# A change to a kernel

A Trainium2 kernel in raw Bass. Each change is traced through the code before it is run; then its result is given, and at the end why.

## The inputs

The reference program's inputs, by name, type and shape:

~~~text
L0_attn_x: float32 [2, 2048, 256]
L0_attn_Wq: float32 [256, 256]
L0_attn_bq: float32 [256]
L0_attn_Wk: float32 [256, 256]
L0_attn_bk: float32 [256]
L0_attn_Wv: float32 [256, 256]
L0_attn_bv: float32 [256]
L0_attn_Wo: float32 [256, 256]
L0_attn_bo: float32 [256]
L0_ffn_w1: float32 [8, 256, 128]
L0_ffn_b1: float32 [8, 128]
L0_ffn_w2: float32 [8, 128, 256]
L0_ffn_b2: float32 [8, 256]
L0_ffn_centroids: float32 [8, 256]
L0_ffn_w_route: float32 [8, 256]
L0_c: float32 [2, 256]
L0_wmod: float32 [256, 1536]
~~~

## The kernel

This version passes the check below. Parts that the changes do not touch are left out, as marked.

~~~python
import math
import concourse.bass as bass
from concourse import mybir
from contextlib import ExitStack
F32 = mybir.dt.float32
F32R = mybir.dt.float32r
ALU = mybir.AluOpType
ACT = mybir.ActivationFunctionType
AXX = mybir.AxisListType.X
P = 128
LN_EPS = 1e-5
DEN_EPS = 1e-6
# ... lines 13 to 16 left out
        self.it, self.h, self.n_units, self.per_batch = it, h, n_units, per_batch
    def plus(self, d):
        k = self.h + d
        return Unit(self.it + k // 2 if k // 2 else self.it, k % 2, self.n_units, self.per_batch)
    def __bool__(self):
        return not isinstance(self.it, int) or 0 <= 2 * self.it + self.h < self.n_units
    def nth(self, i):
        return isinstance(self.it, int) and 2 * self.it + self.h == i
    def count(self, n=1, c=0):
        return self.it * (2 * n) + (self.h * n + c)
    def tile(self, t):
        return self.it * 4 + (2 * self.h + t)
    def batch(self):
        return self.it // (self.per_batch // 2)
def wait(eng, sem, value):
    if isinstance(value, int) and value <= 0:
        return
    eng.wait_ge(sem, value)
HALVES = (0, 64)
# ... lines 36 to 38 left out
def adaln_block(nc, x, wqkvT, rows, cols, woT, w1, w2, b2, cT, wmod, out):
    S, E = x.shape
    B = cT.shape[1]
    NE, _, HID = w1.shape
    NC = E // P
    NT = S // P
    NU = NT // 2
    UPB = NU // B
    D = 16
    NH = E // D
# ... lines 49 to 51 left out
    with ctx:
        def sb(name, shape, dt=F32):
            return ctx.enter_context(nc.sbuf_tensor(name, shape, dt))
        def skip(name, n_bytes):
            sb(name, [P, n_bytes // 4])
        def sem(name):
            return ctx.enter_context(nc.semaphore(name))
        def unit(u):
            return Unit(u // 2, u % 2, NU, UPB)
        def pipeline(eng, step, start, loop_from, loop_to, stop=NU):
            for u in range(start, loop_from):
                step(unit(u))
            with eng.Fori(loop_from // 2, loop_to // 2) as it:
                for h in range(2):
                    step(Unit(it, h, NU, UPB))
            for u in range(loop_to, stop):
                step(unit(u))
        x_sb = sb("x_sb", [P, NT, E])
        q_sb = sb("q_sb", [P, NT, E])
# ... lines 71 to 73 left out
        head_mask = sb("head_mask", [P, P])
        minus_half = sb("minus_half", [P, NE])
# ... lines 76 to 80 left out
        c_wide = sb("c_wide", [P, NC, 32])
        c_silu = c_wide[:, :, 0:B]
        skip("ahead_of_early", 32)
# ... lines 84 to 100 stand in the diff
        qz_hi = sb("qz_hi", [P, NC, E], F32R)
# ... lines 102 to 105 left out
        setup_f = g_bc[:, :, :, :].rearrange("p s j n -> p (s j n)")
# ... lines 107 to 114 stand in the diff
        cols_sb = sb("cols_sb", [P, NC * 2 * NE + NC + NE])
        route_raw = cols_sb[:, 0:NC * 2 * NE].rearrange("p (c n) -> p c n", c=NC)
        bv_sb = cols_sb[:, NC * 2 * NE:NC * 2 * NE + NC]
# ... lines 118 to 129 left out
        route_r = sb("route_r", [P, NC, 4 * NE], F32R)
# ... lines 131 to 143 stand in the diff
        tr_lo = sb("tr_lo", [P, 3, NC, 2 * P], F32R)
# ... lines 145 to 152 stand in the diff
        z = sb("z", [P, 2, NH])
# ... lines 154 to 165 left out
        bank = [ctx.enter_context(nc.psum_tensor(f"bank{i}", [P, 512], F32)) for i in range(8)]
# ... lines 167 to 169 left out
        xn = bank[7][:, :].rearrange("p (t e) -> p t e", t=2)
        lgT = bank[1][0:4 * NE, 0:2 * P]
        lg = bank[1][:, 2 * P:2 * P + 8 * NE].rearrange("p (t k) -> p t k", t=2)
# ... lines 173 to 179 stand in the diff
        const_step = sem("const_step"); const_ready = sem("const_ready")
        c_exp_ready = sem("c_exp_ready"); silu_step = sem("silu_step"); silu_ready = sem("silu_ready")
# ... lines 182 to 189 stand in the diff
        w_hi_done = sem("w_hi_done"); w_hi_end = sem("w_hi_end"); w_ready = sem("w_ready")
        a_bo = sem("a_bo")
# ... lines 192 to 199 stand in the diff
        o_hi = sem("o_hi"); o_lo = sem("o_lo"); o_y = sem("o_y"); o_x1 = sem("o_x1")
        e_st = sem("e_st"); e_stats = sem("e_stats"); e_eps = sem("e_eps"); e_pow = sem("e_pow")
        e_rstd = sem("e_rstd"); e_xn = sem("e_xn"); e_xc = sem("e_xc")
        e_h = sem("e_h"); e_sq = sem("e_sq"); e_n2 = sem("e_n2"); e_rn = sem("e_rn")
        e_tp = sem("e_tp"); e_hi = sem("e_hi"); e_lo = sem("e_lo")
# ... lines 205 to 212 left out
        def wait_alone(eng, met, on, value):
            wait(eng, on, value)
            if not isinstance(value, int):
                eng.sem_inc(met, 1)
# ... lines 217 to 230 left out
        def weight_rows(i, part):
# ... lines 232 to 237 stand in the diff
            return 0 if u.h else 2
# ... lines 239 to 243 left out
        def _(sp):
# ... lines 245 to 250 left out
            def load_wmod(k):
                cols_k = slice(k * 2 * E, (k + 1) * 2 * E)
                sp.dma_start(wmod_sb[:, :, cols_k], wmod_chunks[:, :, cols_k]).then_inc(d_wmod[k], 16)
# ... lines 254 to 260 stand in the diff
            load_x(1, 0)
            load_x(1, 1)
            sp.dma_start(w1_raw[:, 0, :, :], w1[:, 0:P, :].rearrange("e p j -> p e j")).then_inc(d_w, 16)
# ... lines 264 to 272 left out
            sp.dma_start(mod_row[:, :, 4, :], mod_dram[:, 4, :].partition_broadcast(P)).then_inc(bo_got, 16)
            sp.wait_ge(modrow_step, 5)
            for g, k in enumerate(MOD_ROWS):
# ... lines 276 to 281 stand in the diff
            def store(u):
                wait(sp, e_y, u.count(1, 1))
                sp.dma_start(out_tiles[:, bass.ds(u.tile(0), 2), :],
                             x_sb[:, bass.ds(u.tile(0), 2), :]).then_inc(y_out[u.h], 16)
# ... lines 286 to 311 left out
        def _(pool):
            gp = nc.gpsimd
# ... lines 314 to 321 left out
            gp.affine_select(out=heads, in_=heads, compare_op=ALU.is_ge, fill=0.0,
                             base=0, pattern=[[-D, P // D], [0, D]], channel_multiplier=1).then_inc(const_step, 1)
            pool.wait_ge(const_step, 4)
            gp.affine_select(out=heads, in_=heads, compare_op=ALU.is_ge, fill=0.0,
# ... lines 326 to 349 stand in the diff
                b = u.batch()
                wait(pool, a_fm, u.count(2, 2))
                wait_alone(pool, met_g, a_kst, u.count(1, 1))
                gp.tensor_tensor(k_sum[:, b, :, :], k_sum[:, b, :, :], k_sb[:, u.h, :, :], ALU.add).then_inc(a_kst, 1)
            def add_bo(u):
                wait_alone(pool, met_g, a_xn, u.count(1, 1))
                xt = x_sb[:, bass.ds(u.tile(0), 2), :]
                gp.tensor_tensor(xt, xt, of_batch(mod_row[:, :, 4, :], u.batch()).to_broadcast([P, 2, E]), ALU.add)\
                  .then_inc(a_bo, 1)
# ... lines 359 to 366 stand in the diff
                    add_ksum(u.plus(-1))
                if u.nth(UPB + 2):
                    pool.wait_ge(f_ksrow, 1)
                    gp.memset(prod[:, :, D:D + 1], DEN_EPS)
                    make_prod(unit(0))
                if u.nth(UPB + 3):
                    make_qz(unit(0))
                    make_prod(unit(1))
                if u.nth(UPB + 4):
                    make_qz(unit(1))
                if u.nth(UPB + 6):
                    make_prod(unit(2))
                if u.nth(2):
                    pool.wait_ge(bo_got, 16)
                if u.plus(-2) and not any(u.nth(j) for j in range(UPB + 2, NU)):
                    add_bo(u.plus(-2))
# ... lines 383 to 393 left out
            def make_qz(u):
# ... lines 395 to 398 left out
                z4 = z[:, :, :].rearrange("p t (h o) -> p (t h) o", o=1).to_broadcast([P, 2 * NH, D])
                gp.tensor_tensor(n4, q4, z4, ALU.mult).then_inc(o_qz, 1)
# ... lines 401 to 407 stand in the diff
                gp.tensor_scalar(h_n2[:, u.h, :], h_n2[:, u.h, :], NORM_EPS2, None, ALU.max).then_inc(e_n2, 1)
# ... lines 409 to 472 left out
            def normalise_centroids():
                pool.wait_ge(cent_n2_ready, 1)
                gp.tensor_tensor(cent_rn[:, :], cent_n2[:, :], minus_half[:, :], ALU.pow).then_inc(cent_ready, 1)
            step_a(u0)
# ... lines 477 to 483 stand in the diff
            pipeline(gp, step_e, -1, 6, NU - 6)
        @block.scalar
        def _(act):
            ac = nc.scalar
# ... lines 488 to 492 left out
            small = [(bo_raw, rows[0, 2 * E:3 * E].partition_broadcast(B)), (cols_sb[:, :], cols), (b2_raw, b2[0:NE, :])]
            assert len(small) == N_SMALL
# ... lines 495 to 505 stand in the diff
                wait(act, a_lo, u.count(1, -1))
                tp = bank[5][:, :].rearrange(chunks, c=NC)
                for c in range(NC):
                    last = ac.activation(tr_f[:, u.h, c, :], tp[:, c, :], ACT.Identity,
                                         bias=of_batch(mod_col[:, c, :], b), scale=of_batch(mod_col[:, 2 + c, :], b))
# ... lines 511 to 517 stand in the diff
                act.wait_ge(d_w, 48)
                ac.activation(weight_rows(i, 0), w_raw[:, i:i + 1, :], ACT.Copy).then_inc(w_hi_end, 1)
            def negative_part(u, t):
                wait(act, a_qk, u.count(2, t + 1))
                ac.activation(e_sb[:, t, :], bank[2 + t][:, :], ACT.Relu, scale=-1.0).then_inc(a_neg, 1)
# ... lines 523 to 533 stand in the diff
            def hi_o(u):
# ... lines 535 to 537 left out
            def normalise_e(u):
# ... lines 539 to 541 left out
                if u.nth(7):
                    act.wait_ge(f_ready, B)
# ... lines 544 to 555 stand in the diff
            def square(u):
# ... lines 557 to 568 stand in the diff
                    cast_activations(u.plus(1))
                exp_qk(u, 0)
                if u.nth(NU - 1):
                    square(unit(0))
                    hi_e(unit(0))
                negative_part(u, 1)
                exp_qk(u, 1)
                if u.nth(UPB + 6):
                    normalise_e(unit(0))
                if u.nth(UPB + 6):
                    hi_o(unit(1))
                if u.plus(2):
# ... lines 581 to 587 stand in the diff
            normalise(u0)
            act.wait_ge(zero_rows, 1)
# ... lines 590 to 607 left out
            def gelu(u, p):
                wait(act, e_f1, u.count(NP, p + 1))
                for j in range(2):
                    e = 2 * p + j
                    half = bank[2 + p][:, 2 * P * j:2 * P * (j + 1)]
# ... lines 613 to 618 left out
            def step_e(u):
                if u and not u.nth(0):
# ... lines 621 to 626 stand in the diff
# ... lines 627 to 652 left out
                if u:
# ... lines 654 to 660 stand in the diff
            te = nc.tensor
            def mm3(out_ap, l_hi, l_lo, r_hi, r_lo, start, stop, shared=False):
                te.matmul(out_ap, l_hi, r_hi, start=start, stop=False, skip_group_check=shared)
                te.matmul(out_ap, l_hi, r_lo, start=False, stop=False, skip_group_check=shared)
                return te.matmul(out_ap, l_lo, r_hi, start=False, stop=stop, skip_group_check=shared)
            def transposes(of, to):
                dst = to[:, :].rearrange(chunks, c=NC)
                for c in range(NC):
                    for t in range(2):
                        last = te.transpose(dst[:, c, t * P:(t + 1) * P], of[:, t, c * P:(c + 1) * P],
                                            ident[:, :])
                return last
# ... lines 673 to 679 stand in the diff
                    wait(pe, a_lo, u.count(1, 1))
                tok = slice(t * P, (t + 1) * P)
# ... lines 682 to 713 stand in the diff
                    attend(unit(1))
                    tp_e(unit(0))
                if u.plus(1) and not u.nth(0):
# ... lines 717 to 722 stand in the diff
                    tp_o(unit(0))
                if u.nth(UPB + 6):
                    tp_o(unit(1))
                qk(u, 1)
                if u.nth(0):
# ... lines 728 to 738 stand in the diff
                te.matmul(bank[3][:, 0:E], b2_r[:, 0:P], b2_r[:, :], start=True, stop=True)
            pe.wait_ge(d_wmod[0], 16)
# ... lines 741 to 748 left out
            for _ in range(WARM[1]):
                last = te.matmul(bank[3][:, 0:E], b2_r[:, 0:P], b2_r[:, :], start=True, stop=True)
            last.then_inc(warm_done, 1)
# ... lines 752 to 764 stand in the diff
# ... lines 765 to 788 left out
            def attend(u):
# ... lines 790 to 795 left out
                for t in range(2):
                    tok = slice(t * P, (t + 1) * P)
# ... lines 798 to 802 left out
            def tp_e(u):
# ... lines 804 to 810 stand in the diff
# ... lines 811 to 867 left out
            def fill(to, n):
                for _ in range(n):
                    te.matmul(to[:, 0:E], ones_r[:, :], b2_r[:, :], start=True, stop=True)
            def step_e(u):
                early = u.nth(0) or u.nth(1)
                if u and not early:
# ... lines 874 to 880 stand in the diff
# ... lines 881 to 893 left out
                if u and not early:
# ... lines 895 to 906 stand in the diff
                if u.nth(-1):
                    fill(bank[6], 7)
# ... lines 909 to 913 left out
                if u:
# ... lines 915 to 921 stand in the diff
            pipeline(te, step_e, -1, 6, NU - 4)
# ... lines 923 to 925 left out
        def _(dve):
            ve = nc.vector
            TT = ve.tensor_tensor
            ve.memset(b2_r[:, :].bitcast(F32), 0.0).then_inc(zero_first, 1)
            for rows in (bqk_r[:, :], gT_r[:, :, :], g_nat[:, :, :]):
# ... lines 931 to 950 stand in the diff
            ve.tensor_scalar(c_den[:, :, :], c_exp[:, :, :], 1.0, None, ALU.add).then_inc(silu_step, 1)
            dve.wait_ge(silu_step, 1)
            ve.reciprocal(c_rec[:, :, :], c_den[:, :, :]).then_inc(silu_step, 1)
# ... lines 954 to 964 stand in the diff
            ve.tensor_copy(mod_col[:, 0:2, :], mc[:, 0:2, :])
            ve.tensor_scalar(mod_col[:, 2:4, :], mc[:, 2:4, :], 1.0, None, ALU.add).then_inc(modcol_ready, 1)
# ... lines 967 to 976 stand in the diff
            dve.wait_ge(bqk_step, 2)
            TT(bqk_r[32:33, :], bqk_raw[32:33, :], bqk_t[32:33, :].bitcast(F32), ALU.subtract).then_inc(bqk_ready, 1)
# ... lines 979 to 999 left out
            def mod_rows():
# ... lines 1001 to 1003 left out
                for g in (2, 3):
                    rows = slice(32 * g, 32 * g + B)
# ... lines 1006 to 1017 left out
            def feature_map(u, t):
                h = u.h
                wait(dve, a_exp, u.count(2, t + 1))
                if t == 0:
                    wait(dve, a_kv, u.count(1, -1))
                    wait(dve, a_kst, u.count(1, 0))
                ve.scalar_tensor_tensor(q_sb[:, u.tile(t), :], bank[2 + t][:, 0:E], 1.0, e_sb[:, t, 0:E],
# ... lines 1025 to 1036 stand in the diff
                    dve.wait_ge(d_w, 48)
# ... lines 1038 to 1045 left out
            def keep_ksum(b, sums):
                dve.wait_ge(f_ksum, b + 1)
# ... lines 1048 to 1068 stand in the diff
                by_chunk = product[:, :].rearrange(chunks, c=NC)
                TT(by_chunk, by_chunk, mod_row[:, b:b + 1, 0, :].to_broadcast([P, NC, E]), ALU.mult).then_inc(f_m_read, 1)
# ... lines 1071 to 1084 left out
            def add_attention(u):
                wait(dve, o_y, u.count(1, 1))
                wait(dve, a_bo, u.count(1, 1))
                xt = x_sb[:, bass.ds(u.tile(0), 2), :]
                TT(xt, xt, bank[0][:, :].rearrange("p (t e) -> p t e", t=2), ALU.add).then_inc(o_x1, 1)
# ... lines 1090 to 1096 stand in the diff
                shift_b, cb = (of_batch(mod_row[:, :, k, :], b).to_broadcast([P, 2, E]) for k in (1, 2))
                TT(xn, xn, cb, ALU.mult).then_inc(e_xc, 1)
# ... lines 1099 to 1105 stand in the diff
                TT(tr_lo[:, h, :, :].rearrange("p c n -> p (c n)"), norm_bank(u)[:, :],
                   tr_hi[:, h, :, :].rearrange("p c n -> p (c n)").bitcast(F32), ALU.subtract).then_inc(e_lo, 1)
# ... lines 1108 to 1176 left out
            def step_e(u):
                if u.nth(0):
                    gate(u, 0)
                    gate(u, 1)
                    keep_ksum(1, bank[6][:, 0:E])
                if u.plus(1):
# ... lines 1183 to 1189 stand in the diff
                    denominators(u.plus(4))
# ... lines 1191 to 1232 left out
                    place_kv(1)
# ... lines 1234 to 1241 stand in the diff
                    denominators(unit(1))
                if u.nth(NU - 1):
                    denominators(unit(2))
                if not u.nth(0) and not u.nth(1):
                    split_weights(u)
                if u.nth(NU - 1):
                    dve.wait_ge(w_ready, NU)
                if u.plus(1) and not cast_late(u.plus(1)):
                    split_a(u.plus(1))
                feature_map(u, 0)
                if u.nth(NU - 1):
                    lo_e(unit(0))
                    add_attention(unit(1))
                feature_map(u, 1)
                if u.nth(0) or u.nth(1):
# ... lines 1257 to 1267 stand in the diff
                    lo_m(0, bank[1])
                    lo_o(unit(0))
                if u.nth(UPB + 5):
                    add_attention(unit(0))
                    stats_e(unit(0))
# ... lines 1273 to 1280 stand in the diff
            mod_rows()
            bias_o()
# ... lines 1283 to 1290 stand in the diff
                dve.wait_ge(last_f2, t + 1)
                TT(y_g[:, t, :], sums(unit(NU - 1), t), mod_row[:, B - 1, 3, :], ALU.mult).then_inc(last_scaled, 1)
# ... lines 1293 to 1295 left out
def kernel(**inputs):
# ... lines 1297 to 1300 left out
    B, S, E = a["attn_x"].shape
# ... lines 1302 to 1324 left out
~~~

## The check

Each version is built for the chip and then run in the instruction-level simulator with its race detector on. The run must end, and the outputs must be finite and agree with the reference within bounds. A version can fail by a data race, a semaphore race, a deadlock, NaN or inf, wrong values, a read of memory that it has not written, or a refusal by the build. The simulator fills memory that was never written with NaN and refuses most reads of bytes that still belong to an earlier tile.

## Change 1, to the kernel above

~~~diff
--- before.py
+++ after.py
@@ -84,17 +84,21 @@
         early = sb("early", [P, NC * 6 * E])
         wmod_sb = early[:, :].rearrange("p (c n) -> p c n", c=NC)
         qz = early[:, 0:2 * E].rearrange("p (t e) -> p t e", t=2)
-        kv_b = early[:, 4 * E:4 * E + P].rearrange("p (c n) -> p c n", c=NC)
+        wv_sb = early[:, 2 * E:4 * E].rearrange("p (c n) -> p c n", c=NC)
+        kv_b = early[:, 4 * E:5 * E].rearrange("p (c n) -> p c n", c=NC)
         kv_m = early[:, 5 * E:6 * E].rearrange("p (c n) -> p c n", c=NC)
-        prod = early[:, 6 * E:6 * E + 2 * NH * (D + 1)].rearrange("p (k d) -> p k d", d=D + 1)
+        n_prod = 2 * NH * (D + 1)
+        prod = early[:, 6 * E:6 * E + n_prod].rearrange("p (k d) -> p k d", d=D + 1)
+        xk_sb = early[:, 6 * E + n_prod:6 * E + n_prod + NC * NC * (P + 1)].rearrange(
+            "p (c k n) -> p c k n", c=NC, k=NC)
         mod_col = sb("mod_col", [P, 4, B])
         mod_row = sb("mod_row", [P, B, 5, E])
         hid_pair = sb("hid_pair", [P, 2, NP * 4 * P], F32R)
         hid_hi, hid_lo = (hid_pair[:, i, :].rearrange("p (s j n) -> p s j n", s=NP, j=2) for i in range(2))
         setup_r = hid_pair[:, :, :].rearrange("p i n -> p (i n)")
-        n_qkv = NC * 3 * E
-        wqkv_hi, wqkv_lo = (setup_r[:, i * n_qkv:(i + 1) * n_qkv].rearrange("p (c n) -> p c n", c=NC) for i in range(2))
-        wqkv_raw = q_sb[:, 0:NC * 3, :].rearrange("p (c k) e -> p c (k e)", c=NC)
+        n_qk = NC * 2 * E
+        wqk_hi, wqk_lo = (setup_r[:, i * n_qk:(i + 1) * n_qk].rearrange("p (c n) -> p c n", c=NC) for i in range(2))
+        wqk_raw = q_sb[:, 0:NC * 2, :].rearrange("p (c k) e -> p c (k e)", c=NC)
         m_hi = sb("m_hi", [P, B, NC, E], F32R)
         m_lo = sb("m_lo", [P, B, NC, E], F32R)
         skip("ahead_of_qz", 64)
@@ -107,8 +111,8 @@
         bqk_raw, bo_raw = setup_f[0:33, 0:2 * E], setup_f[0:B, 2 * E:3 * E]
         b2_raw = setup_f[0:NE, 3 * E:4 * E]
         mod_of = setup_f[:, 4 * E:5 * E]
-        bqk_t = setup_r[0:33, 2 * n_qkv:2 * n_qkv + 2 * E]
-        b2_t = setup_r[0:NE, 2 * n_qkv + 2 * E:2 * n_qkv + 3 * E]
+        bqk_t = setup_r[0:33, 2 * n_qk:2 * n_qk + 2 * E]
+        b2_t = setup_r[0:NE, 2 * n_qk + 2 * E:2 * n_qk + 3 * E]
         gate_sign, gate_abs, gate_size = (q_sb[0:64, 8 + k, :] for k in range(3))
         skip("ahead_of_bqk", 128)
         bqk_r = sb("bqk_r", [P, 2 * E], F32R)
@@ -131,13 +135,15 @@
         cent_sq = sb("cent_sq", [P, NC, NE])
         cent_n2 = sb("cent_n2", [P, NE])
         cent_rn = sb("cent_rn", [P, NE])
-        stats = sb("stats", [P, 4, 2, 6])
-        mv = sb("mv", [P, 4, 2, 2])
-        var_eps = sb("var_eps", [P, 4, 2])
-        neg_mean = sb("neg_mean", [P, 4, 2])
-        rstd = sb("rstd", [P, 4, 2])
-        neg_mr = sb("neg_mr", [P, 4, 2])
-        nat = sb("nat", [P, 2, 2, E])
+        SLOTS = 4
+        stats = sb("stats", [P, SLOTS + 2, 2, 6])
+        mv = sb("mv", [P, SLOTS + 2, 2, 2])
+        var_eps = sb("var_eps", [P, SLOTS + 2, 2])
+        neg_mean = sb("neg_mean", [P, SLOTS + 2, 2])
+        rstd = sb("rstd", [P, SLOTS + 2, 2])
+        neg_mr = sb("neg_mr", [P, SLOTS + 2, 2])
+        nat = sb("nat", [P, SLOTS, 2, E])
+        nat_e = sb("nat_e", [P, 2, E])
         tr_f = sb("tr_f", [P, 2, NC, 2 * P])
         skip("ahead_of_tr", 192)
         tr_hi = sb("tr_hi", [P, 3, NC, 2 * P], F32R)
@@ -145,8 +151,7 @@
         e_sb = sb("e_sb", [P, 2, 2 * E])
         k_sb = sb("k_sb", [P, 2, 2, E])
         y_g = k_sb[:, 1, :, :]
-        v_sb = sb("v_sb", [P, 2, 2, E])
-        kv_acc = sb("kv_acc", [P, B, NC, 64])
+        bv_all = sb("bv_all", [P, NC])
         ksum_row = sb("ksum_row", [P, B, E])
         ga_bo = ksum_row[0:B, 0, :]
         den = sb("den", [P, 2, NH])
@@ -173,7 +178,7 @@
         scratch = bank[1][:, 2 * P + 8 * NE:]
         logit, second_of, g_sel = (
             scratch[:, 2 * i * NE:2 * (i + 1) * NE].rearrange("p (t e) -> p t e", t=2) for i in range(3))
-        d_c = sem("d_c"); d_wmod = [sem(f"d_wmod{k}") for k in range(3)]; d_qkv = [sem(f"d_qkv{c}") for c in range(NC)]
+        d_c = sem("d_c"); d_wmod = [sem(f"d_wmod{k}") for k in range(3)]; d_qk = [sem(f"d_qk{c}") for c in range(NC)]
         d_wo = sem("d_wo"); d_w = sem("d_w"); d_small = sem("d_small"); d_bias = sem("d_bias")
         x_in = [sem(f"x_in{h}") for h in range(2)]
         y_out = [sem(f"y_out{h}") for h in range(2)]
@@ -182,8 +187,8 @@
         modcol_done = sem("modcol_done"); modcol_ready = sem("modcol_ready")
         modrow_done = sem("modrow_done"); modrow_step = sem("modrow_step"); modrow_read = sem("modrow_read")
         bo_ready = sem("bo_ready"); bo_put = sem("bo_put"); bo_got = sem("bo_got"); mod_put = sem("mod_put"); mod_got = sem("mod_got")
-        qkv_step = sem("qkv_step"); qkv_ready = sem("qkv_ready")
-        zero_rows = sem("zero_rows"); zero_first = sem("zero_first"); warm_done = sem("warm_done"); ones_ready = sem("ones_ready")
+        qk_step = sem("qk_step"); qk_ready = sem("qk_ready")
+        zero_rows = sem("zero_rows"); wide_ready = sem("wide_ready"); d_wv = sem("d_wv"); zero_first = sem("zero_first"); warm_done = sem("warm_done"); ones_ready = sem("ones_ready")
         cent_done = sem("cent_done"); cent_n2_ready = sem("cent_n2_ready"); cent_ready = sem("cent_ready")
         cent_sq_ready = sem("cent_sq_ready"); route_step = sem("route_step"); route_ready = sem("route_ready")
         b2_split = sem("b2_split"); b2_ready = sem("b2_ready")
@@ -192,8 +197,8 @@
         bqk_step = sem("bqk_step"); bqk_ready = sem("bqk_ready")
         a_st = sem("a_st"); a_eps = sem("a_eps"); a_stats = sem("a_stats"); a_pow = sem("a_pow"); a_rstd = sem("a_rstd")
         a_xn = sem("a_xn"); a_tp = sem("a_tp"); a_hf = sem("a_hf"); a_hi = sem("a_hi"); a_hi_end = sem("a_hi_end"); a_lo = sem("a_lo")
-        a_qk = sem("a_qk"); a_v = sem("a_v"); a_exp = sem("a_exp"); a_vs = sem("a_vs"); a_neg = sem("a_neg")
-        a_fm = sem("a_fm"); a_kst = sem("a_kst"); a_kv = sem("a_kv"); a_acc = sem("a_acc")
+        a_qk = sem("a_qk"); a_exp = sem("a_exp"); a_neg = sem("a_neg")
+        a_fm = sem("a_fm"); a_kst = sem("a_kst"); a_kv = sem("a_kv"); f_acc = sem("f_acc"); f_shift = sem("f_shift"); f_kvt = sem("f_kvt"); f_bv = sem("f_bv")
         f_ksum = sem("f_ksum"); f_ksrow = sem("f_ksrow"); f_step = sem("f_step"); f_kvm = sem("f_kvm")
         f_m = sem("f_m"); f_m_hi = sem("f_m_hi"); f_m_read = sem("f_m_read"); f_ready = sem("f_ready")
         o_prod = sem("o_prod"); o_den = sem("o_den"); o_z = sem("o_z"); o_qz = sem("o_qz"); o_tp = sem("o_tp")
@@ -232,6 +237,15 @@
             if isinstance(i, int) and i >= NE:
                 return w2_parts[part][:, i - NE:i - NE + 1, :]
             return w1_parts[part][:, bass.ds(i, 1), :]
+        def slot_of(u):
+            return u.count() % SLOTS
+        def rstd_call(u):
+            return u if u < SLOTS else SLOTS + (u - SLOTS) // 2
+        def xk_bank(b):
+            return bank[6 if b else 4][:, :]
+        def kvt(b, c):
+            at = 4 * P - (P + 1) if b else c * (P + 1)
+            return bank[1][:, at:at + P + 1]
         def norm_bank(u):
             return bank[1] if u.nth(0) else bank[0]
         def place_e(u):
@@ -254,7 +268,7 @@
             load_x(0, 0)
             load_wmod(0)
             for c in range(NC):
-                sp.dma_start(wqkv_raw[:, c, :], wqkvT[c * P:(c + 1) * P, :]).then_inc(d_qkv[c], 16)
+                sp.dma_start(wqk_raw[:, c, :], wqkvT[c * P:(c + 1) * P, 0:2 * E]).then_inc(d_qk[c], 16)
             load_x(0, 1)
             load_wmod(1)
             load_wmod(2)
@@ -276,6 +290,7 @@
                 sp.dma_start(mod_dram[:, k, :], mod_of[32 * g:32 * g + B, :]).then_inc(mod_put, 16)
             sp.wait_ge(mod_put, 16 * len(MOD_ROWS))
             sp.dma_start(mod_row[:, :, 0:4, :], mod_dram[:, 0:4, :].partition_broadcast(P)).then_inc(mod_got, 16)
+            sp.dma_start(wv_sb, wqkvT[:, 2 * E:3 * E].rearrange("(c p) n -> p c n", p=P)).then_inc(d_wv, 16)
             with sp.Fori(4, NU // 2) as it:
                 for h in range(2):
                     load_x(it, h)
@@ -326,24 +341,26 @@
                              base=D - 1, pattern=[[D, P // D], [0, D]], channel_multiplier=-1)\
               .then_inc(const_ready, 1)
             gp.memset(k_sum[:, :, :, :], 0.0).then_inc(a_kst, 1)
-            def make_rstd(u, i, eps, power, done):
-                gp.tensor_scalar(neg_mean[:, i, :], mv[:, i, :, 0], -1.0, None, ALU.mult)
-                gp.tensor_scalar(var_eps[:, i, :], mv[:, i, :, 1], LN_EPS, None, ALU.add).then_inc(eps, 1)
-                wait(pool, eps, u.count(1, 1))
-                gp.tensor_tensor(rstd[:, i, :], var_eps[:, i, :], minus_half[:, 0:2], ALU.pow).then_inc(power, 1)
-                wait(pool, power, u.count(1, 1))
-                gp.tensor_tensor(neg_mr[:, i, :], neg_mean[:, i, :], rstd[:, i, :], ALU.mult).then_inc(done, 1)
-            def rstd_a(u):
-                wait(pool, a_stats, u.count(1, 1))
-                wait_alone(pool, met_g, a_xn, u.count(1, -1))
-                make_rstd(u, u.h, a_eps, a_pow, a_rstd)
+            def make_rstd(made, i, n, eps, power, done):
+                of = slice(i, i + n)
+                halves = minus_half[:, 0:2 * n].rearrange("p (i t) -> p i t", t=2)
+                gp.tensor_scalar(neg_mean[:, of, :], mv[:, of, :, 0], -1.0, None, ALU.mult)
+                gp.tensor_scalar(var_eps[:, of, :], mv[:, of, :, 1], LN_EPS, None, ALU.add).then_inc(eps, 1)
+                wait(pool, eps, made)
+                gp.tensor_tensor(rstd[:, of, :], var_eps[:, of, :], halves, ALU.pow).then_inc(power, 1)
+                wait(pool, power, made)
+                gp.tensor_tensor(neg_mr[:, of, :], neg_mean[:, of, :], rstd[:, of, :], ALU.mult).then_inc(done, 1)
+            def rstd_a(u, n=1):
+                wait(pool, a_stats, u.count(1, n))
+                wait(pool, a_xn, u.count(1, n - SLOTS))
+                make_rstd(rstd_call(u.count()) + 1, slot_of(u), n, a_eps, a_pow, a_rstd)
             def split_lo(u):
                 h = u.h
                 if cast_late(u):
                     wait(pool, a_hi_end, u.count(1, 1) - (UPB + 1))
                 else:
                     wait(pool, a_hi, u.count(1, 1))
-                wait(pool, a_v, u.count(1, -1))
+                wait(pool, a_qk, u.count(2, -2))
                 gp.tensor_tensor(tr_lo[:, h, :, :], tr_f[:, h, :, :], tr_hi[:, h, :, :].bitcast(F32), ALU.subtract)\
                   .then_inc(a_lo, 1)
             def add_ksum(u):
@@ -359,8 +376,10 @@
             def step_a(u):
                 if u.nth(UPB + 6):
                     rstd_e(unit(0))
-                if u.plus(2):
+                if u.nth(0) or u.nth(1):
                     rstd_a(u.plus(2))
+                elif u.plus(2) and not u.h:
+                    rstd_a(u.plus(2), 2)
                 if u.plus(1):
                     split_lo(u.plus(1))
                 if u.plus(-1):
@@ -401,7 +420,7 @@
             def rstd_e(u):
                 wait(pool, e_stats, u.count(1, 1))
                 wait_alone(pool, met_g, e_xn, u.count(1, -1))
-                make_rstd(u, 2 + u.h, e_eps, e_pow, e_rstd)
+                make_rstd(u.count(1, 1), SLOTS + u.h, 1, e_eps, e_pow, e_rstd)
             def norm_e(u):
                 wait(pool, e_lgn, u.count(1, -1))
                 wait_alone(pool, met_g, e_sq, u.count(2, 2))
@@ -477,7 +496,8 @@
             step_a(unit(1))
             normalise_centroids()
             step_a(unit(2))
-            pipeline(gp, step_a, 3, 4, UPB)
+            for u in range(3, NU):
+                step_a(unit(u))
             norm_e(u0)
             make_qz(unit(2))
             add_ksum(unit(NU - 1))
@@ -495,11 +515,12 @@
             for to, of in small:
                 act.dma_start(to, of).then_inc(d_small, 16)
             def normalise(u):
-                wait(act, a_rstd, u.count(1, 1))
-                wait(act, a_tp, u.count(1, 0))
+                i = slot_of(u)
+                wait(act, a_rstd, rstd_call(u.count()) + 1)
+                wait(act, a_kv, u.count(1, 1 - SLOTS))
                 for t in range(2):
-                    last = ac.activation(nat[:, 0, t, :], x_sb[:, u.tile(t), :], ACT.Identity,
-                                         bias=neg_mr[:, u.h, t:t + 1], scale=rstd[:, u.h, t:t + 1])
+                    last = ac.activation(nat[:, i, t, :], x_sb[:, u.tile(t), :], ACT.Identity,
+                                         bias=neg_mr[:, i, t:t + 1], scale=rstd[:, i, t:t + 1])
                 last.then_inc(a_xn, 1)
             def modulate(u, b):
                 wait(act, a_tp, u.count(1, 1))
@@ -511,7 +532,7 @@
                 last.then_inc(a_hf, 1)
             def cast_activations(u):
                 wait(act, a_hf, u.count(1, 1))
-                wait(act, a_v, u.count(1, -1))
+                wait(act, a_qk, u.count(2, -2))
                 ac.activation(tr_hi[:, u.h, :, :], tr_f[:, u.h, :, :], ACT.Copy).then_inc(a_hi_end, 1)
             def cast_weights(u):
                 i = u.count(1, 0)
@@ -523,11 +544,14 @@
             def exp_qk(u, t):
                 wait(act, a_neg, u.count(2, t + 1))
                 ac.activation(e_sb[:, t, :], e_sb[:, t, :], ACT.Exp, scale=-1.0).then_inc(a_exp, 1)
-            def keep_v(u):
-                wait(act, a_v, u.count(1, 1))
-                wait(act, a_kv, u.count(1, -1))
-                ac.activation(v_sb[:, u.h, :, :].rearrange("p t e -> p (t e)"), bank[4][:, :], ACT.Copy)\
-                  .then_inc(a_vs, 1)
+            def scale_xk(b):
+                act.wait_ge(a_kv, UPB * (b + 1))
+                wait(act, f_kvm, b)
+                for c in range(NC):
+                    last = ac.activation(xk_sb[:, c, :, 0:P],
+                                         xk_bank(b)[:, c * E:(c + 1) * E].rearrange("p (k n) -> p k n", k=NC), ACT.Identity,
+                                         scale=mod_col[:, 2 + c, b:b + 1])
+                last.then_inc(f_acc, 1)
             def hi_m(b, product):
                 act.wait_ge(f_m_read, b + 1)
                 ac.activation(m_hi[:, b, :, :].rearrange("p c n -> p (c n)"), product[:, :], ACT.Copy).then_inc(f_m_hi, 1)
@@ -544,12 +568,12 @@
                 wait(act, e_h, u.count(1, 0))
                 for t in range(2):
                     last = ac.activation(xn[:, t, :], x_sb[:, u.tile(t), :], ACT.Identity,
-                                         bias=neg_mr[:, 2 + u.h, t:t + 1], scale=rstd[:, 2 + u.h, t:t + 1])
+                                         bias=neg_mr[:, SLOTS + u.h, t:t + 1], scale=rstd[:, SLOTS + u.h, t:t + 1])
                 last.then_inc(e_xn, 1)
             def hi_e(u):
                 wait(act, e_tp, u.count(1, 1))
                 if u.nth(1):
-                    act.wait_ge(a_v, NU - 1)
+                    act.wait_ge(a_qk, 2 * (NU - 1))
                 wait(act, e_f1, u.count(NP, -NP))
                 ac.activation(tr_hi[:, place_e(u), :, :].rearrange("p c n -> p (c n)"), norm_bank(u)[:, :], ACT.Copy)\
                   .then_inc(e_hi, 1)
@@ -557,12 +581,14 @@
                 wait(act, e_h, u.count(1, 1))
                 wait(act, e_rn, u.count(1, -1))
                 for t in range(2):
-                    ac.activation(xn[:, t, :], nat[:, 1, t, :], ACT.Square,
+                    ac.activation(xn[:, t, :], nat_e[:, t, :], ACT.Square,
                                   accum_out=h_n2[:, u.h, t:t + 1]).then_inc(e_sq, 1)
             def step_a(u):
                 if u.nth(UPB + 4):
                     hi_m(0, bank[1])
                 negative_part(u, 0)
+                if u.nth(UPB + 1):
+                    scale_xk(0)
                 if u.plus(1):
                     modulate(u.plus(1), u.plus(1).batch())
                 if u.plus(1) and cast_late(u.plus(1)):
@@ -581,7 +607,6 @@
                     normalise(u.plus(2))
                 if u.nth(UPB + 4):
                     hi_o(unit(0))
-                keep_v(u)
                 if u.plus(1) and weights_late(u.plus(1)):
                     cast_weights(u.plus(1))
             u0 = unit(0)
@@ -621,6 +646,8 @@
                     gelu(u, 0)
                 if u.nth(-1):
                     gelu(u.plus(1), 0)
+                if u.nth(-1):
+                    scale_xk(1)
                 if u.plus(3):
                     hi_o(u.plus(3))
                 if u:
@@ -654,7 +681,8 @@
                     hi_hid(u, 3)
                 if u.nth(4):
                     hi_m(1, bank[7])
-            pipeline(ac, step_a, 0, 2, UPB)
+            for u in range(NU):
+                step_a(unit(u))
             pipeline(ac, step_e, -1, 6, NU - 4)
         @block.tensor
         def _(pe):
@@ -673,7 +701,7 @@
             def tp_a(u):
                 wait(pe, a_xn, u.count(1, 1))
                 wait(pe, a_hf, u.count(1, 0))
-                transposes(nat[:, 0, :, :], bank[5]).then_inc(a_tp, 1)
+                transposes(nat[:, slot_of(u), :, :], bank[5]).then_inc(a_tp, 1)
             def qk(u, t):
                 h = u.h
                 if t == 0:
@@ -682,32 +710,30 @@
                 wait(pe, a_fm, u.count(2, t - 1))
                 for c in range(NC):
                     mm3(bank[2 + t][:, :], tr_hi[:, h, c, tok], tr_lo[:, h, c, tok],
-                        wqkv_hi[:, c, 0:2 * E], wqkv_lo[:, c, 0:2 * E], c == 0, False)
+                        wqk_hi[:, c, :], wqk_lo[:, c, :], c == 0, False)
                 if u.nth(0) and t == 0:
                     pe.wait_ge(ones_ready, 1)
                     pe.wait_ge(bqk_ready, 1)
                 te.matmul(bank[2 + t][:, :], ones_r[:, :], bqk_r[:, :], start=False, stop=True).then_inc(a_qk, 1)
-            def v(u):
-                h = u.h
-                wait(pe, a_vs, u.count(1, 0))
+            def xk(u):
+                b, first_of_batch, last_of_batch = u.batch(), u.nth(0) or u.nth(UPB), u.nth(UPB - 1) or u.nth(NU - 1)
+                wait(pe, a_fm, u.count(2, 2))
                 for t in range(2):
-                    tok = slice(t * P, (t + 1) * P)
                     for c in range(NC):
-                        last = mm3(bank[4][:, t * E:(t + 1) * E], tr_hi[:, h, c, tok], tr_lo[:, h, c, tok],
-                                   wqkv_hi[:, c, 2 * E:3 * E], wqkv_lo[:, c, 2 * E:3 * E], c == 0, c == NC - 1)
-                last.then_inc(a_v, 1)
-            def kv(u):
-                h = u.h
-                wait(pe, a_fm, u.count(2, 2))
-                wait(pe, a_vs, u.count(1, 1))
-                wait(pe, a_acc, u.count(1, 1))
-                for c in range(NC):
-                    for t in range(2):
-                        for half in HALVES:
-                            f = slice(c * P + half, c * P + half + 64)
-                            last = te.matmul(bank[6][half:half + 64, c * 64:(c + 1) * 64], v_sb[:, h, t, f],
-                                             k_sb[:, h, t, f], start=(t == 0), stop=(t == 1))
+                        last = te.matmul(xk_bank(b)[:, c * E:(c + 1) * E], nat[:, slot_of(u), t, c * P:(c + 1) * P],
+                                         k_sb[:, u.h, t, :], start=(first_of_batch and t == 0 and c == 0),
+                                         stop=(last_of_batch and t == 1), skip_group_check=True)
                 last.then_inc(a_kv, 1)
+            def kv_of(b, c):
+                pe.wait_ge(d_wv, 16)
+                pe.wait_ge(f_acc, b + 1)
+                pe.wait_ge(f_shift, b + 1)
+                if b:
+                    pe.wait_ge(f_step, 2 + c)
+                for k in range(NC):
+                    last = te.matmul(kvt(b, c), wv_sb[:, k, c * P:(c + 1) * P], xk_sb[:, k, c, :],
+                                     start=(k == 0), stop=(k == NC - 1))
+                last.then_inc(f_kvt, 1)
             def step_a(u):
                 qk(u, 0)
                 if u.nth(NU - 1):
@@ -717,6 +743,9 @@
                     tp_a(u.plus(1))
                 if u.nth(UPB + 1):
                     sum_k(0, bank[0][:, 0:E])
+                if u.nth(UPB + 2):
+                    for c in range(NC):
+                        kv_of(0, c)
                 if u.nth(UPB + 3):
                     make_m(0, bank[1])
                 if u.nth(UPB + 4):
@@ -728,11 +757,8 @@
                     tp_a(u.plus(1))
                 if u.nth(UPB + 5):
                     attend(unit(0))
-                if u.nth(NU - 1):
-                    kv(u.plus(-1))
-                v(u)
-                if u.plus(-1) and not u.nth(NU - 1):
-                    kv(u.plus(-1))
+                if u.plus(-1):
+                    xk(u.plus(-1))
             u0 = unit(0)
             pe.wait_ge(zero_first, 1)
             for _ in range(WARM[0]):
@@ -752,13 +778,13 @@
             def mod_rows():
                 pe.wait_ge(d_wmod[1], 16)
                 pe.wait_ge(d_wmod[2], 16)
-                pe.wait_ge(a_acc, 1)
+                pe.wait_ge(wide_ready, 1)
                 for c in range(NC):
                     for g, k in enumerate(MOD_ROWS):
                         last = te.matmul(bank[7][32 * g:32 * (g + 1), 0:E], c_wide[:, c, :],
                                          wmod_sb[:, c, (2 + k) * E:(3 + k) * E], start=(c == 0), stop=(c == NC - 1))
                 last.then_inc(modrow_done, 1)
-            pe.wait_ge(qkv_ready, NC)
+            pe.wait_ge(qk_ready, NC)
             step_a(u0)
             mod_rows()
             pe.wait_ge(cent_sq_ready, 1)
@@ -804,7 +830,7 @@
                 wait(pe, e_h, u.count(1, 1))
                 if u.plus(1) and not u.nth(0):
                     wait(pe, o_x1, u.count(1, 2))
-                transposes(nat[:, 1, :, :], norm_bank(u)).then_inc(e_tp, 1)
+                transposes(nat_e, norm_bank(u)).then_inc(e_tp, 1)
             def route(u):
                 h = place_e(u)
                 wait(pe, e_lo, u.count(1, 1))
@@ -874,7 +900,7 @@
                     first(u, 0)
                 if u.nth(-1):
                     first(u.plus(1), 0)
-                    kv(unit(NU - 1))
+                    xk(unit(NU - 1))
                 if u.plus(3):
                     tp_o(u.plus(3))
                 if u and not early:
@@ -895,12 +921,14 @@
                     first(u, 2)
                 if u.plus(-1):
                     second(u.plus(-1), 3)
+                if u.nth(2) or u.nth(3):
+                    kv_of(1, u.count(1, -2))
                 if u and not u.nth(0):
                     first(u, 3)
                 if u.nth(0):
                     second(u, 0)
                 if u.nth(-1):
-                    pe.wait_ge(a_acc, NU + 1)
+                    pe.wait_ge(f_acc, B)
                     fill(bank[6], 7)
                 if u.plus(2):
                     tp_e(u.plus(2))
@@ -915,7 +943,8 @@
                     second(u, 1)
                 if u.plus(2):
                     route(u.plus(2))
-            pipeline(te, step_a, 2, 4, UPB)
+            for u in range(2, NU):
+                step_a(unit(u))
             pe.wait_ge(b2_ready, 3)
             pe.wait_ge(route_ready, 1)
             route(u0)
@@ -931,20 +960,20 @@
                 last = ve.memset(rows.bitcast(F32), 0.0)
             last.then_inc(zero_rows, 1)
             ve.memset(ones_r[:, :].bitcast(F32), 1.0).then_inc(ones_ready, 1)
-            ve.memset(c_wide[:, :, B:], 0.0)
-            ve.memset(kv_acc[:, :, :, :], 0.0).then_inc(a_acc, 1)
-            def stats_of(u, h, x_ready, st, done, pooled):
+            ve.memset(c_wide[:, :, B:], 0.0).then_inc(wide_ready, 1)
+            def stats_of(u, h, x_ready, st, done, pooled, pooled_to):
                 x_ready()
                 for t in range(2):
                     last = ve.bn_stats(stats[:, h, t, :], x_sb[:, u.tile(t), :])
                 last.then_inc(st, 1)
-                wait(dve, pooled, u.count(1, -1))
+                wait(dve, pooled, pooled_to)
                 wait_alone(dve, met_v, st, u.count(1, 1))
                 for t in range(2):
                     last = ve.bn_aggr(mv[:, h, t, :], stats[:, h, t, :])
                 last.then_inc(done, 1)
             def stats_a(u):
-                stats_of(u, u.h, lambda: dve.wait_ge(x_in[u.h], (u.it + 1) * 16), a_st, a_stats, a_rstd)
+                pooled_to = rstd_call(u.count(1, -SLOTS)) + 1 if u.plus(-SLOTS) else 0
+                stats_of(u, slot_of(u), lambda: dve.wait_ge(x_in[u.h], (u.it + 1) * 16), a_st, a_stats, a_rstd, pooled_to)
             u0 = unit(0)
             stats_a(u0)
             dve.wait_ge(c_exp_ready, 1)
@@ -954,11 +983,11 @@
             dve.wait_ge(silu_step, 2)
             TT(c_silu[:, :, :], c_sb[:, :, :], c_rec[:, :, :], ALU.mult).then_inc(silu_ready, 1)
             def low_weights(c):
-                dve.wait_ge(qkv_step, c + 1)
-                TT(wqkv_lo[:, c, :], wqkv_raw[:, c, :], wqkv_hi[:, c, :].bitcast(F32), ALU.subtract)\
-                  .then_inc(qkv_ready, 1)
-            dve.wait_ge(d_qkv[0], 16)
-            ve.tensor_copy(wqkv_hi[:, 0, :], wqkv_raw[:, 0, :]).then_inc(qkv_step, 1)
+                dve.wait_ge(qk_step, c + 1)
+                TT(wqk_lo[:, c, :], wqk_raw[:, c, :], wqk_hi[:, c, :].bitcast(F32), ALU.subtract)\
+                  .then_inc(qk_ready, 1)
+            dve.wait_ge(d_qk[0], 16)
+            ve.tensor_copy(wqk_hi[:, 0, :], wqk_raw[:, 0, :]).then_inc(qk_step, 1)
             low_weights(0)
             dve.wait_ge(modcol_done, 1)
             mc = bank[0][:, 0:4 * B].rearrange("p (k b) -> p k b", b=B)
@@ -967,10 +996,10 @@
             def split_a(u):
                 h = u.h
                 wait(dve, a_hf, u.count(1, 1))
-                wait(dve, a_v, u.count(1, -1))
+                wait(dve, a_qk, u.count(2, -2))
                 ve.tensor_copy(tr_hi[:, h, :, :], tr_f[:, h, :, :]).then_inc(a_hi, 1)
-            dve.wait_ge(d_qkv[1], 16)
-            ve.tensor_copy(wqkv_hi[:, 1, :], wqkv_raw[:, 1, :]).then_inc(qkv_step, 1)
+            dve.wait_ge(d_qk[1], 16)
+            ve.tensor_copy(wqk_hi[:, 1, :], wqk_raw[:, 1, :]).then_inc(qk_step, 1)
             low_weights(1)
             dve.wait_ge(a_hi, 1)
             TT(tr_lo[:, 0, :, :], tr_f[:, 0, :, :], tr_hi[:, 0, :, :].bitcast(F32), ALU.subtract).then_inc(a_lo, 1)
@@ -1025,12 +1054,10 @@
                                         ALU.add, ALU.max)
                 ve.scalar_tensor_tensor(k_sb[:, h, t, :], bank[2 + t][:, E:2 * E], 1.0, e_sb[:, t, E:2 * E],
                                         ALU.add, ALU.max).then_inc(a_fm, 1)
-            def add_kv(u):
-                b = u.batch()
-                wait(dve, a_kv, u.count(1, 1))
-                wait(dve, a_acc, u.count(1, 1))
-                acc = kv_acc[:, b, :, :].rearrange("p c n -> p (c n)")
-                TT(acc, acc, bank[6][:, 0:P], ALU.add).then_inc(a_acc, 1)
+            def keep_shift(b):
+                wait(dve, f_kvt, NC * b)
+                shift = mod_col[:, 0:NC, b:b + 1].to_broadcast([P, NC, NC])
+                ve.tensor_copy(xk_sb[:, :, :, P], shift).then_inc(f_shift, 1)
             def split_weights(u):
                 i = u.count(1, 0)
                 if isinstance(i, int):
@@ -1048,21 +1075,17 @@
                 ve.tensor_copy(ksum_row[:, b, :], sums).then_inc(f_ksrow, 1)
             def mask_kv(b, c):
                 dve.wait_ge(f_ksrow, b + 1)
-                dve.wait_ge(a_acc, UPB * (b + 1) + 1)
-                wait(dve, f_m, b)
-                for half in HALVES:
-                    rows = slice(half, half + 64)
-                    last = ve.scalar_tensor_tensor(kv_b[rows, c, :],
-                                                   ksum_row[rows, b, c * P + half:c * P + half + 64],
-                                                   bv_sb[rows, c:c + 1], kv_acc[rows, b, c, :], ALU.mult, ALU.add)
-                last.then_inc(f_step, 1)
+                dve.wait_ge(f_kvt, NC * b + c + 1)
+                made = kvt(b, c)
+                TT(bv_all[:, c:c + 1], bv_sb[:, c:c + 1], made[:, P:P + 1], ALU.add).then_inc(f_bv, 1)
+                dve.wait_ge(f_bv, NC * b + c + 1)
+                ve.scalar_tensor_tensor(kv_b[:, c, :], ksum_row[:, b, c * P:(c + 1) * P], bv_all[:, c:c + 1],
+                                        made[:, 0:P], ALU.mult, ALU.add).then_inc(f_step, 1)
             def place_kv(b):
                 dve.wait_ge(f_step, NC * (b + 1))
-                for half in HALVES:
-                    rows = slice(half, half + 64)
-                    mask = head_mask[rows, half:half + 64].rearrange("p (o n) -> p o n", o=1).to_broadcast([64, NC, 64])
-                    last = TT(kv_m[rows, :, half:half + 64], kv_b[rows, :, :], mask, ALU.mult)
-                last.then_inc(f_kvm, 1)
+                wait(dve, f_m, b)
+                mask = head_mask[:, :].rearrange("p (o n) -> p o n", o=1).to_broadcast([P, NC, P])
+                TT(kv_m, kv_b, mask, ALU.mult).then_inc(f_kvm, 1)
             def scale_m(b, product):
                 dve.wait_ge(f_m, b + 1)
                 dve.wait_ge(mod_got, 16)
@@ -1090,7 +1113,7 @@
             def stats_e(u):
                 def x_ready():
                     wait_alone(dve, met_v, o_x1, u.count(1, 1))
-                stats_of(u, 2 + u.h, x_ready, e_st, e_stats, e_rstd)
+                stats_of(u, SLOTS + u.h, x_ready, e_st, e_stats, e_rstd, u.count(1, -1))
             def modulate_e(u):
                 h, b = u.h, u.batch()
                 wait(dve, e_xn, u.count(1, 1))
@@ -1099,7 +1122,7 @@
                 wait(dve, e_tp, u.count(1, 0))
                 wait(dve, e_sq, u.count(2, 0))
                 wait(dve, e_xc, u.count(1, 1))
-                TT(nat[:, 1, :, :], xn, shift_b, ALU.add).then_inc(e_h, 1)
+                TT(nat_e[:, :, :], xn, shift_b, ALU.add).then_inc(e_h, 1)
             def lo_e(u):
                 h = place_e(u)
                 wait(dve, e_hi, u.count(1, 1))
@@ -1183,7 +1206,6 @@
                     gates_a(u.plus(1))
                 if u.nth(-1):
                     stats_e(unit(1))
-                    add_kv(unit(NU - 1))
                 if u.nth(5):
                     lo_m(1, bank[7])
                 if u.plus(4) and (u.nth(0) or u.nth(1)):
@@ -1234,8 +1256,6 @@
                 if u.nth(4):
                     scale_m(1, bank[7])
             def step_a(u):
-                if u.plus(-2):
-                    add_kv(u.plus(-2))
                 if u.nth(UPB + 3):
                     denominators(unit(0))
                 if u.nth(UPB + 4):
@@ -1257,11 +1277,12 @@
                     split_weights(u)
                 if u.nth(UPB + 1):
                     keep_ksum(0, bank[0][:, 0:E])
-                    ve.memset(kv_m[:, :, :], 0.0)
+                    keep_shift(0)
+                if u.nth(UPB + 2):
                     mask_kv(0, 0)
-                if u.nth(UPB + 2):
                     mask_kv(0, 1)
                     place_kv(0)
+                    keep_shift(1)
                 if u.nth(UPB + 3):
                     scale_m(0, bank[1])
                 if u.nth(UPB + 4):
@@ -1273,8 +1294,12 @@
                 if u.nth(UPB + 6):
                     lo_o(unit(1))
                     modulate_e(unit(0))
-                if u.plus(3):
-                    stats_a(u.plus(3))
+                if u.nth(0):
+                    stats_a(unit(3))
+                if u.nth(1):
+                    stats_a(unit(4))
+                if u.plus(4) and not u.nth(0):
+                    stats_a(u.plus(4))
             stats_a(unit(2))
             split_b2()
             step_a(u0)
@@ -1283,8 +1308,8 @@
             clip_centroids()
             step_a(unit(1))
             split_route()
-            pipeline(ve, step_a, 2, 4, UPB)
-            add_kv(unit(NU - 2))
+            for u in range(2, NU):
+                step_a(unit(u))
             pipeline(ve, step_e, -1, 6, NU - 6)
             dve.wait_ge(e_y, NU - 1)
             for t in range(2):
~~~

### Trace

1. Hunks in order.
 - `early` is re-cut for `wv_sb`, a wider `kv_b` and `xk_sb`; `wqkv_*` becomes `wqk_*`.
 - The stats tiles get SLOTS + 2 slots, `nat` four, `nat_e` one. `v_sb` and `kv_acc` go; `bv_all` comes.
 - Semaphores: `a_v`, `a_vs`, `a_acc` go; `f_acc`, `f_shift`, `f_kvt`, `f_bv`, `d_wv`, `wide_ready` come.
 - Helpers `slot_of`, `rstd_call`, `xk_bank`, `kvt`.
 - SP loads Wv later. Pool pairs rstd calls. ACT drops `keep_v`, adds `scale_xk`. PE swaps `v`/`kv` for `xk`/`kv_of`. DVE drops `add_kv`, adds `keep_shift`, rewrites `mask_kv`/`place_kv`, moves `stats_a`. The step_a loops are unrolled.

2. Sizes. The indices fit E=256, NC=2, NH=16, B=2, NE=8, NU=16, UPB=8. In `early`: qz 0–512, wv 512–1024, kv_b 1024–1280, kv_m 1280–1536, prod 1536–2080, xk_sb 2080–2596, within 3072, with no overlap. Setup: n_qk=1024, so b2_t ends at 2816 of 4096. SBUF: `nat` +4 KiB, `nat_e` +2 KiB, `v_sb` −4 KiB, `kv_acc` −1 KiB. Net growth is about 1 KiB; the total cannot be formed.

3. Does the Wv load overwrite `wmod_sb` while PE reads it? SP issues it after `sp.wait_ge(mod_put, 16 * len(MOD_ROWS))`. Those stores carry the rows that follow PE's `modrow_done`, and the mod_col matmuls sit earlier on PE. The wait covers it. PE reads Wv after `pe.wait_ge(d_wv, 16)`.

4. The algebra. v = Wvᵀ(scale·nat + shift) + bv. `xk` accumulates natᵀk by input chunk c, and `scale_xk` multiplies by `mod_col[:, 2 + c]`. `kv_of` contracts input chunk k with `wv_sb[:, k, cP..]` and `xk_sb[:, k, c, :]`. Column P holds shift per input chunk, broadcast over the output chunk, so `made[:, P]` is Wvᵀshift. `mask_kv` adds ksum·(bv + that). Rows are v features and columns k features, as before. `place_kv` now writes all of `kv_m`, so the dropped memset leaves no unwritten byte.

5. PSUM bits in `xk`. Both 256-column groups share one bank; start is set only for first unit, t=0, c=0. The Trainium skill's PSUM page says that clears the whole bank's bits, and a later matmul without it overwrites where the bit is clear. So c=1 overwrites at first, then everything accumulates over eight units. Any start in bank 4 or 6 between would break it: the printed step_a writes use banks 0, 1, 2, 3, 5; `fill(bank[6], 7)` follows `pe.wait_ge(f_acc, B)`. Where `tp_o` writes is left out.

6. `nat` slots. `normalise(u)` waits a_kv ≥ u−3. For u=4 that is 1, xk(0) done, slot 0 free. ACT step 2 needs it; PE issues xk(0) in step 1. For u=15, a_kv ≥ 12 is xk(11), PE step 12, and ACT normalises 15 in step 13. No cycle. The transposes of that slot precede xk on PE.

7. rstd calls. Singles give units 0–3, counts 1–4; Pool step 2 makes 4 and 5 (count 5), step 4 makes 6 and 7 (count 6). rstd_call(4)+1=5, rstd_call(7)+1=6. Pool step 2 waits a_stats ≥ 6: DVE step 1 does stats 4 and 5. Step 12 makes 14, 15 on a_stats ≥ 16; stats_a(15) is in DVE step 11. WAR on `mv`: stats_a(8) waits a_rstd ≥ 5, which is the call for unit 4. WAR on rstd: a_xn ≥ u−2 covers both slots. `minus_half[:, 0:4]` fits eight columns.

8. tr_hi/tr_lo waits. a_qk ≥ 2u−2 means qk(u−2,1) finished, the last reader now that `v` is gone. `hi_e(1)` waits 30, which is qk(14); its place is 0. Good. k_sb: feature_map(u) waits a_kv ≥ u−1, so xk(u−2) has read that half.

9. Batch 0 chain. ACT step 9 waits a_kv ≥ 8 (PE step 8), gives f_acc=1. DVE step 9 gives f_shift=1. PE step 10 runs kv_of(0,0) and (0,1), f_kvt=2, before qk(10,1). DVE step 10 masks after feature_map(10,1); f_step=2, f_kvm=1. keep_shift(1) waits f_kvt ≥ 2, so its write follows the reads. Does DVE's read of `mod_col` lack a same-engine wait? DVE has waited on `a_hf`, raised by ACT after it reads mod_col, so the write had completed.

10. Batch 1 chain. xk(15) in PE step −1 gives a_kv=16; ACT's scale_xk(1) has f_kvm ≥ 1 and gives f_acc=2, ahead of `fill`. The gelu before it waits on first(0,0), issued earlier on PE. kv_of(1,0) in step 2 waits f_step 2; kv_of(1,1) in step 3 waits f_step 3, so mask_kv(1,0) has read the shared columns 383–511. `bv_all` is rewritten only after f_kvt ≥ 3, past the old reader.

11. Is bank 1 safe in step_e? lgT takes 0–255, lg 256–319, scratch 320–367; no column overlaps 383–511. kv_of(1)'s start clears the bank's bits, harmless unless a group is open, and PE runs each group whole. The open question is bank sharing: gates on DVE for unit 3 against kv_of(1,0) on PE in step 2, and mask_kv(1,0) against a later `route`. The Trainium skill's PSUM page forbids two engines in one bank and quadrant at once. The lines between (PE 881–893, DVE 1191–1232) are left out, including where mask_kv(1,·) sits; a mask call placed before DVE step 2's partners could also stall. The printed lines neither show the collision nor exclude it.

12. Operand legality. `mask_kv` has one PSUM tensor input per instruction; Pool touches only SBUF; each matmul stays within one bank (129 or 256 columns), with both operands fp32. kv_b to place_kv is guarded by f_step, kv_m reuse by `wait(dve, f_m, b)`. c_wide's memset now signals `wide_ready`, awaited by mod_rows.

13. Unrolling. Every helper takes integer units already, since the prologue and the UPB tail used them; `isinstance` branches hold for 2–7, with `weight_rows` giving w1 rows for i<8.

14. Weighing. Every printed chain closes. The riskiest new access is kvt(1,c) in bank 1 beside the router; `pe.wait_ge(f_step, 2 + c)` closes its reuse, while its neighbours on the bank are partly unseen. Next come a bank conflict and then a stall there. The forecast is a pass.

Verdict before the run: it passes the check (chance of passing: 71 in 100).

### Result

The version failed with a data race.

~~~text
PsumBankConflict: PSUM bank conflict (core 0): PE WRITE(bank1) and the earlier DVE READ(bank1) both use PSUM bank 1, partitions 0-31, and nothing orders them: the earlier instruction is DVE instruction #347 and engine PE is only synchronized with DVE instructions through #342.
Prior Instruction I-5044 : DVE TensorTensor wait:S[e_gstep]>=16 out=[dt.float32@g_nat_set:[[64, 128], [32, 2], [1, 8]]] in=[dt.float32@bank1_set+352:[[512, 128], [1, 16]], dt.float32@g_rec_set:[[2, 128], [1, 2], [0, 8]]] op=AluOpType.mult  update:S[e_gnat]++1
Current Instruction I-3016 :  PE Matmult wait:S[f_step]>=2 out=[dt.float32@bank1_set+383:[[512, 128], [1, 129]]] in=[dt.float32@early_set+2080:[[3072, 128], [1, 129]], dt.float32@early_set+512:[[3072, 128], [1, 128]]] start_tensor_calc=True stop_tensor_calc=False tile_size=(128, 128) tile_position=(0, 0) 
~~~

## Trying a fix

Step 11 named this pair and left it open: PE I-3016, kv_of(1, 0) at bank1+383, against DVE #347, the gate read at bank1+352; PE knows DVE only through #342. Its f_step wait covers no gate. PE needs e_gnat first, likely 4 + c, and mask_kv's f_step before route.

~~~diff
--- before.py
+++ after.py
@@ -731,4 +731,5 @@
                 if b:
                     pe.wait_ge(f_step, 2 + c)
+                    pe.wait_ge(e_gnat, 4 + c)
                 for k in range(NC):
                     last = te.matmul(kvt(b, c), wv_sb[:, k, c * P:(c + 1) * P], xk_sb[:, k, c, :],
@@ -942,4 +943,6 @@
                 if u:
                     second(u, 1)
+                if u.nth(2) or u.nth(3):
+                    pe.wait_ge(f_step, u.count(1, 1))
                 if u.plus(2):
                     route(u.plus(2))
~~~

If each unit raises e_gnat once, counts 4 and 5 put kv_of(1, c) after the gates of units 3 and 4. The f_step waits 3 and 4 then put route after mask_kv's reads of bank 1. The risks are a different e_gnat count, a gate transpose into bank 1 ahead of route, and a deadlock if mask_kv(1, c) stands later than DVE steps 2 and 3, in left-out lines. A pass is somewhat likelier than not. Chance of passing: 60 in 100.

The patched version passed the check.

The run confirms that the patched version passes the check; it was not run on a chip. It cures the reported fault with a real wait on PE, keeps the change whole, and gives up any overlap of `kv_of(1, c)` with the gates awaited. The counts `4 + c` and the place of `mask_kv(1, c)` were guessed at left-out lines. No run left out the `f_step` wait ahead of `route` while keeping the `e_gnat` wait, so the need for it is unproven.

## Why change 1 failed

Any two engines on one bank × quadrant have to be ordered, whatever the columns: the message applies this rule, and the Trainium skill's PSUM page gives it. Before the change the kv matmuls wrote bank 6 and `mask_kv` read `kv_acc` in SBUF, so this product never met the router's bank. On a chip an overlap raises `PSUM_COLLISION` and a colliding read mostly returns wrong data, by that page; how often the two meet there is not run.

The trace in hindsight. Step 11 named the right place and then left it at "neither show the collision nor exclude it". Step 14, after "Every printed chain closes", ranked a bank conflict behind the reuse of the columns and still forecast a pass.

Step 10 took "kv_of(1,0) in step 2 waits f_step 2" as part of a sound chain without asking which event supplies the 2. `mask_kv(0, 1)` supplies it, and `place_kv(0)` waits for the same value in batch 0, so the wait orders nothing that DVE does in step_e. It does order the batch 0 mask reads, and the wait for 3 before `kv_of(1, 1)` does order `mask_kv(1, 0)`, as step 10 says.

The `scratch` and `g_sel` lines, the start column of `kvt(1, c)` and the waits of `kv_of` were all printed; no wait there names a gate semaphore. The column check of step 11 does not bear on a bank conflict. The stall suggested there did not show in the run of the patched version.

To carry over. When a matmul output moves into a PSUM bank that another engine reads or writes in the same quadrants, find for each such access a wait that orders the two: one on the PE for an access that comes first, or one on the other engine for an access that comes after the matmul. A semaphore value already reached in an earlier batch orders nothing newer, and disjoint columns do not help.
